# A change to a kernel

A Trainium2 kernel in Tile for eight cores. Each change is traced through the code before it is run; then its result is given, and at the end why.

## The inputs

From the reference program:

~~~python
kernel_name = 'mk_xattn_ffn_d1_seqx_r4_ccf8cf'
~~~

The reference program's inputs, by name, type and shape, before any split over the cores:

~~~text
x: bfloat16 [4, 512, 512]
ctx_1024: bfloat16 [4, 512, 256]
L0_xattn_in_proj_w: bfloat16 [512, 256]
L0_xattn_conv_w: bfloat16 [512, 4]
L0_xattn_conv_b: bfloat16 [512]
L0_xattn_x_proj_w: bfloat16 [48, 512]
L0_xattn_dt_proj_w: bfloat16 [512, 16]
L0_xattn_dt_proj_b: bfloat16 [512]
L0_xattn_A_log: bfloat16 [512, 16]
L0_xattn_D: bfloat16 [512]
L0_ffn_w_gate: bfloat16 [2048, 512]
L0_ffn_w_up: bfloat16 [2048, 512]
L0_ffn_w_down: bfloat16 [512, 2048]
~~~

## The kernel

This version passes the check below.

~~~python
import concourse.bass as bass
from concourse import mybir
F32 = mybir.dt.float32
BF = mybir.dt.bfloat16
AF = mybir.ActivationFunctionType
ALU = mybir.AluOpType
PSUM = bass.MemoryType.PSUM
P = 128
L = 512
NS = 16
CH = 128
NCH = L // CH
SEG = CH + 2
HN = 8
TOK = 64
EPS = 1e-5
GROUPS = [list(range(8))]
def input_shard_spec():
    bat = ("core_a", "core_b")
    all8 = ("core_a", "core_b", "hbm")
    return {
        "x": (bat, None, None),
        "ctx_1024": (bat, None, None),
        "L0_xattn_dt_proj_w": ("hbm", None),
        "L0_xattn_dt_proj_b": ("hbm",),
        "L0_xattn_A_log": ("hbm", None),
        "L0_xattn_D": ("hbm",),
        "L0_ffn_w_gate": (all8, None),
        "L0_ffn_w_up": (all8, None),
        "L0_ffn_w_down": (None, all8),
    }
def kernel(tc, ins, outs):
    nc = tc.nc
    V, S, G, T, SP = nc.vector, nc.scalar, nc.gpsimd, nc.tensor, nc.sync
    out = outs[0]
    from contextlib import ExitStack
    with ExitStack() as es:
        sb = es.enter_context(tc.tile_pool(name="sb", bufs=1))
        w1 = es.enter_context(tc.tile_pool(name="w1", bufs=2))
        pp = es.enter_context(tc.tile_pool(name="pp", bufs=3, space=PSUM))
        py = es.enter_context(tc.tile_pool(name="py", bufs=2, space=PSUM))
        pf = es.enter_context(tc.tile_pool(name="pf", bufs=1, space=PSUM))
        es.enter_context(tc.manual_schedule())
        pr_es = ExitStack()
        pr = pr_es.enter_context(tc.tile_pool(name="pr", bufs=1))
        def t(shape, dt, name):
            return sb.tile(shape, dt, name=name)
        def tp(shape, dt, name):
            return pr.tile(shape, dt, name=name)
        def flat(x):
            return x[:].rearrange("p a b -> p (a b)")
        wgT = t([P, 8, 4 * 256], BF, "wgT")
        wuT = t([P, 8, 4 * 256], BF, "wuT")
        wdT = t([P, 8, 2 * 512], BF, "wdT")
        wgs = t([P, 4, 256], BF, "wgs")
        wus = t([P, 4, 256], BF, "wus")
        wds = t([P, 2, 512], BF, "wds")
        xsend = [t([P, 8, 32], BF, f"xsend{c}") for c in range(NCH)]
        xrecv = [t([P, 8, 32], BF, f"xrecv{c}") for c in range(NCH)]
        osend = [t([P, 256], BF, f"osend{c}") for c in range(NCH - 1)] + [t([TOK, 512], BF, "osend_l")]
        orecv = [t([P, 8, 256], BF, f"orecv{c}") for c in range(NCH - 1)] + [t([TOK, 8, 512], BF, "orecv_l")]
        shared = [wgT[:], wuT[:], wdT[:]] + [a[:] for a in xrecv] + [a[:] for a in orecv]
        ctx_sb = tp([P, 4, 256], BF, "ctx_sb")
        W_sb = tp([P, 4, 256], BF, "W_sb")
        cw_sb = tp([P, 4, 4], BF, "cw_sb")
        cb_sb = tp([P, 4], BF, "cb_sb")
        xp_sb = tp([P, 512], BF, "xp_sb")
        dtw_sb = tp([P, 2, P], BF, "dtw_sb")
        al_sb = tp([P, 2, NS], BF, "al_sb")
        dtb_sb = tp([P, 2], BF, "dtb_sb")
        D_sb = tp([P, 2], BF, "D_sb")
        xz = tp([P, 2, L], BF, "xz")
        xc = t([P, 4, 256], BF, "xc")
        wg_sb = tp([P, 2, 512], BF, "wg_sb")
        wu_sb = tp([P, 2, 512], BF, "wu_sb")
        wd_sb = t([P, 4, 256], BF, "wd_sb")
        ctx_src = ins["ctx_1024"][0].rearrange("(lb p) d -> p lb d", p=P)
        ones = t([P, P], BF, "ones")
        onesd = t([P, P], BF, "onesd")
        ident = t([P, P], BF, "ident")
        V.memset(ones[:], 1.0)
        G.affine_select(
            out=ident[:], in_=ones[:], compare_op=ALU.is_equal, fill=0.0, base=0,
            pattern=[[-1, P]], channel_multiplier=1,
        )
        G.memset(xp_sb[:], 0.0)
        G.memset(dtw_sb[:], 0.0)
        S.preload_act_table_set("exp_and_others")
        SP.dma_start(out=W_sb[:], in_=ins["L0_xattn_in_proj_w"][:, :].rearrange("(et p) d -> p et d", p=P))
        SP.dma_start(out=cw_sb[:], in_=ins["L0_xattn_conv_w"][:, :].rearrange("(et p) k -> p et k", p=P))
        SP.dma_start(out=ctx_sb[:], in_=ctx_src)
        SP.dma_start(out=al_sb[:], in_=ins["L0_xattn_A_log"][:, :].rearrange("(et p) n -> p et n", p=P))
        SP.dma_start(out=wg_sb[:], in_=ins["L0_ffn_w_gate"][:, :].rearrange("(hb p) d -> p hb d", p=P))
        SP.dma_start(out=xp_sb[0:48, :], in_=ins["L0_xattn_x_proj_w"][:, :])
        SP.dma_start(out=cb_sb[:], in_=ins["L0_xattn_conv_b"][:].rearrange("(et p) -> p et", p=P))
        SP.dma_start(out=dtw_sb[:, :, 0:16], in_=ins["L0_xattn_dt_proj_w"][:, :].rearrange("(et p) r -> p et r", p=P))
        SP.dma_start(out=dtb_sb[:], in_=ins["L0_xattn_dt_proj_b"][:].rearrange("(et p) -> p et", p=P))
        hs = SP.snap(SP.partition_id() % 2)
        SP.dma_start(
            out=xz[:], in_=ins["x"][0][bass.ds(hs * 256, 256), :].rearrange("(et p) l -> p et l", p=P)
        )
        hv = V.snap(V.partition_id() % 2)
        SP.dma_start(out=wu_sb[:], in_=ins["L0_ffn_w_up"][:, :].rearrange("(hb p) d -> p hb d", p=P))
        SP.dma_start(out=wd_sb[:], in_=ins["L0_ffn_w_down"][:, :].rearrange("(db p) h -> p db h", p=P))
        SP.dma_start(out=D_sb[:], in_=ins["L0_xattn_D"][:].rearrange("(et p) -> p et", p=P))
        SP.dma_start(
            out=xc[:], in_=ins["x"][0][:, bass.ds(hs * 256, 256)].rearrange("(lb p) e -> p lb e", p=P)
        )
        nsem = 3 + 2 * NCH
        cc = es.enter_context(tc.collective(replica_groups=GROUPS, shared_outs=shared, sems=nsem))
        sems = list(cc.sems)
        def bcast(dst, src, sem, **kw):
            inc = cc.remote_dma_broadcast_einops(dst, src, remote_sem=sem, **kw)
            cc.wait_inc(sem, inc, acquire=[dst])
        V.memset(onesd[:], 1.0 / 512.0)
        epst = t([P, 1], F32, "epst")
        V.memset(epst[:], EPS)
        nonesd = t([P, P], BF, "nonesd")
        V.memset(nonesd[:], -1.0 / 512.0)
        xin = tp([P, 4, 3 + L], BF, "xin")
        V.memset(xin[:, :, 0:3], 0.0)
        NAB = 4
        abuf = [t([P, HN, SEG], F32, f"abuf{i}") for i in range(NAB)]
        bbuf = [t([P, HN, SEG], BF, f"bbuf{i}") for i in range(NAB)]
        for i in range(NAB):
            G.memset(abuf[i][:, :, 0:2], 0.0)
            G.memset(bbuf[i][:, :, 0:2], 0.0)
        mhalf = t([P, 2], F32, "mhalf")
        G.memset(mhalf[:], -0.5)
        nb = [0]
        slots = [(pp, "pro"), (pp, "pro"), (pp, "pro"), (py, "y"), (py, "y"), (pf, "g"), (pf, "u"), (pf, "o")]
        def bank(shape, dt):
            pool, tag = slots[nb[0] % 8]
            nb[0] += 1
            return pool.tile(shape, dt, name="bk_" + tag, tag=tag)
        def transposes(blocks, ncols=1024):
            ps = bank([P, ncols], BF)
            for i, blk in enumerate(blocks):
                T.transpose(ps[:, i * P:(i + 1) * P], blk, ident[:])
            return ps
        ctxT = tp([P, 2, L], BF, "ctxT")
        WT = tp([P, 2, 512], BF, "WT")
        diagw = tp([P, 4, 4, P], BF, "diagw")
        xpT = tp([P, 4, P], BF, "xpT")
        dtT = tp([P, 256], BF, "dtT")
        u = t([P, 4, L], BF, "u")
        xdbl = t([P, L], BF, "xdbl")
        delta = t([P, 2, L], F32, "delta")
        du = t([P, 2, L], BF, "du")
        uown = t([P, 2, L], BF, "uown")
        Bbc = t([P, NCH, NS, CH], BF, "Bbc")
        Cbc = t([P, NCH, NS, CH], BF, "Cbc")
        bc_dram = nc.dram_tensor("bc_dram", [NCH, 32, CH], BF)
        HL = 256
        wps = bank([P, P], F32)
        for i in range(26):
            T.matmul(wps[:], ones[:], ones[:], start=True, stop=True)
        for e2 in range(2):
            ps = transposes([W_sb[:, et, db * P:(db + 1) * P] for db in range(2) for et in (2 * e2, 2 * e2 + 1)], 512)
            dst, src = WT[:, :, e2 * 256:e2 * 256 + 256], ps[:].rearrange("p (a b) -> p a b", a=2)
            if e2 == 0:
                S.copy(dst, src)
            else:
                V.tensor_copy(dst, src)
        for lh in range(2):
            ps = transposes([ctx_sb[:, lb, db * P:(db + 1) * P] for db in range(2) for lb in range(2 * lh, 2 * lh + 2)], 512)
            dst, src = ctxT[:, :, lh * 256:lh * 256 + 256], ps[:].rearrange("p (a b) -> p a b", a=2)
            if lh == 1:
                S.copy(dst, src)
            else:
                V.tensor_copy(dst, src)
        def taps(eng, et):
            for k in range(4):
                eng.tensor_scalar(diagw[:, et, k, :], ident[:], cw_sb[:, et, k:k + 1], None, ALU.mult)
        taps(V, 0)
        taps(V, 1)
        taps(G, 3)
        aexp = t([P, 2, NS], F32, "aexp")
        Aneg = t([P, 2, NS], F32, "Aneg")
        S.activation(aexp[:], al_sb[:], AF.Exp)
        G.tensor_scalar(Aneg[:], aexp[:], -1.0, None, ALU.mult)
        def inproj(l0):
            for e2 in range(2):
                ps = bank([P, 2, HL], F32)
                for e in range(2):
                    et = 2 * e2 + e
                    for db in range(2):
                        T.matmul(ps[:, e, :], WT[:, db, et * P:(et + 1) * P], ctxT[:, db, l0:l0 + HL], start=db == 0, stop=db == 1)
                dst = xin[:, 2 * e2:2 * e2 + 2, 3 + l0:3 + l0 + HL]
                if e2 == 0:
                    S.copy(dst, ps[:])
                else:
                    V.tensor_copy(dst, ps[:])
        cb_f = t([P, 4], F32, "cb_f")
        def conv(l0, e2):
            ps = bank([P, 2, HL], F32)
            for e in range(2):
                et = 2 * e2 + e
                for k in range(4):
                    T.matmul(ps[:, e, :], diagw[:, et, k, :], xin[:, et, l0 + k:l0 + k + HL], start=k == 0, stop=k == 3)
            for e in range(2):
                et = 2 * e2 + e
                S.activation(u[:, et, l0:l0 + HL], ps[:, e, :], AF.Silu, bias=cb_f[:, et:et + 1])
        inproj(0)
        taps(V, 2)
        inproj(256)
        S.preload_act_table_set("silu_and_others")
        V.tensor_copy(cb_f[:], cb_sb[:])
        ps = transposes([wg_sb[:, hb, db * P:(db + 1) * P] for db in range(4) for hb in range(2)])
        V.tensor_copy(flat(wgs), ps[:])
        bcast(wgT[:], flat(wgs), sems[0], repeat="R p f -> S p R f")
        ps = transposes([xp_sb[:, et * P:(et + 1) * P] for et in range(4)], 512)
        V.tensor_copy(flat(xpT), ps[:])
        ps = transposes([dtw_sb[:, et, :] for et in range(2)], 256)
        V.tensor_copy(dtT[:], ps[:])
        st = t([P, 2, 6], F32, "st")
        mv = t([P, 2, 2], F32, "mv")
        for et in range(2):
            V.bn_stats(st[:, et, :], xz[:, et, :])
        for et in range(2):
            V.bn_aggr(mv[:, et, :], st[:, et, :])
        ve = t([P, 2], F32, "ve")
        rstd = t([P, 2], F32, "rstd")
        V.tensor_scalar(ve[:], mv[:, :, 1], EPS, None, ALU.add)
        G.tensor_tensor(rstd[:], ve[:], mhalf[:, 0:2], ALU.pow)
        zt = tp([P, 2, L], BF, "zt")
        sz = t([P, 2, L], BF, "sz")
        dtb_f = t([P, 2], F32, "dtb_f")
        V.tensor_copy(dtb_f[:], dtb_sb[:])
        conv(0, 0)
        conv(0, 1)
        conv(256, 0)
        def xproj(l0):
            ps = bank([P, HL], F32)
            for et in range(4):
                T.matmul(ps[:], xpT[:, et, :], u[:, et, l0:l0 + HL], start=et == 0, stop=et == 3)
            V.tensor_copy(xdbl[:, l0:l0 + HL], ps[:])
        def bounce(src, c0):
            SP.dma_start(
                out=bc_dram[c0:c0 + 2, :, :].rearrange("c n l -> n c l"), in_=src.rearrange("n (c l) -> n c l", c=2),
            )
        def dtproj(l0):
            ps = bank([P, 2, HL], F32)
            for et in range(2):
                T.matmul(ps[:, et, :], dtT[:, et * P:(et + 1) * P], xdbl[:, l0:l0 + HL], start=True, stop=True)
            return ps
        def softplus(ps, l0):
            for et in range(2):
                S.activation(delta[:, et, l0:l0 + HL], ps[:, et, :], AF.Softplus, bias=dtb_f[:, et:et + 1])
        def own(l0):
            V.tensor_copy(uown[:, :, l0:l0 + HL], u[:, bass.ds(hv * 2, 2), l0:l0 + HL])
        def mkdu(l0):
            V.tensor_tensor(du[:, :, l0:l0 + HL], delta[:, :, l0:l0 + HL], uown[:, :, l0:l0 + HL], ALU.mult)
        def load_bc(c, which):
            if which == 0:
                SP.dma_start(out=Bbc[:, c, :, :], in_=bc_dram[c, 0:16, :].partition_broadcast(P))
            else:
                SP.dma_start(out=Cbc[:, c, :, :], in_=bc_dram[c, 16:32, :].partition_broadcast(P))
        for et in range(2):
            V.tensor_scalar(zt[:, et, :], xz[:, et, :], mv[:, et, 0:1], rstd[:, et:et + 1], ALU.subtract, ALU.mult)
        xproj(0)
        bounce(xdbl[16:48, 0:256], 0)
        load_bc(0, 0)
        load_bc(0, 1)
        load_bc(1, 0)
        load_bc(1, 1)
        S.activation(flat(sz), flat(zt), AF.Silu)
        conv(256, 1)
        S.preload_act_table_set("softplus")
        pe0 = dtproj(0)
        xproj(256)
        pe1 = dtproj(256)
        softplus(pe0, 0)
        softplus(pe1, 256)
        S.preload_act_table_set("exp_and_others")
        own(0)
        own(256)
        mkdu(0)
        def exps(g):
            c, et, hf = g // 4, (g % 4) // 2, g % 2
            a = abuf[g % NAB]
            for n in range(HN):
                S.activation(
                    a[:, n, 2:], delta[:, et, c * CH:(c + 1) * CH], AF.Exp, scale=Aneg[:, et, hf * HN + n:hf * HN + n + 1]
                )
        def bmul(g):
            c, et, hf = g // 4, (g % 4) // 2, g % 2
            b = bbuf[g % NAB]
            dus = du[:, et, c * CH:(c + 1) * CH]
            V.tensor_tensor(
                b[:, :, 2:], dus.unsqueeze(1).to_broadcast([P, HN, CH]), Bbc[:, c, hf * HN:(hf + 1) * HN, :], ALU.mult,
            )
        exps(0)
        exps(1)
        ps = transposes([wu_sb[:, hb, db * P:(db + 1) * P] for db in range(4) for hb in range(2)])
        V.tensor_copy(flat(wus), ps[:])
        ps = transposes([wd_sb[:, db, hb * P:(hb + 1) * P] for hb in range(2) for db in range(4)])
        V.tensor_copy(flat(wds), ps[:])
        bcast(wuT[:], flat(wus), sems[1], repeat="R p f -> S p R f")
        bcast(wdT[:], flat(wds), sems[2], repeat="R p f -> S p R f")
        mkdu(256)
        bmul(0)
        bmul(1)
        xT = t([P, 2, L], BF, "xT")
        xd2 = t([P, HL], BF, "xd2")
        diagD = t([P, 2, P], BF, "diagD")
        wgv = wgT[:].rearrange("p r (d h) -> p r d h", d=4)
        wuv = wuT[:].rearrange("p r (d h) -> p r d h", d=4)
        wdv = wdT[:].rearrange("p r (h d) -> p r h d", h=2)
        def rest():
            ps = transposes([xc[:, lb, et * P:(et + 1) * P] for et in range(2) for lb in range(4)])
            V.tensor_copy(flat(xT), ps[:])
            for et in range(2):
                V.tensor_scalar(diagD[:, et, :], ident[:], D_sb[:, et:et + 1], None, ALU.mult)
            G.tensor_copy(xd2[:], xdbl[:, 256:512])
            bounce(xd2[16:48, :], 2)
            for c in (2, 3):
                load_bc(c, 0)
                load_bc(c, 1)
            yield
        pr_es.close()
        wk = es.enter_context(tc.tile_pool(name="wk", bufs=2, reuse_waits="tile"))
        def centred(r):
            def rt(i):
                return r[:].rearrange("p (b i) t -> p b i t", i=2).rearrange("p b h (e t) -> p b (h e) t", e=2)[:, :, i, :]
            xcp = pp.tile([P, 4, 4, 16], F32, name="xcp", tag="pro")
            T.matmul(xcp[:], ident[:], flat(r), start=True, stop=False)
            for j in range(4):
                T.matmul(xcp[:], nonesd[:], rt(j).unsqueeze(2).to_broadcast([P, 4, 4, 16]), start=False, stop=j == 3)
            return xcp
        def flat3(x):
            return x[:].rearrange("p a b c -> p (a b c)")
        def squares(xcp):
            sq = wk.tile([P, 4, TOK], BF, name="sq", tag="sq")
            S.activation(sq[:].rearrange("p d (b t) -> p b d t", b=4), xcp[:], AF.Square)
            xcn = wk.tile([P, 4, 4, 16], BF, name="xcn", tag="xcn")
            S.copy(flat3(xcn), flat3(xcp))
            return sq, xcn
        def proj(ps, wv, xn, blocks):
            for i, H in enumerate(blocks):
                for d in range(4):
                    T.matmul(ps[:, i, :], wv[:, H // 2, d, (H % 2) * P:(H % 2 + 1) * P], xn[:, :, d, :], start=d == 0, stop=d == 3)
        def down(o, gt, blocks, first, last):
            for i, H in enumerate(blocks):
                for d in range(4):
                    T.matmul(
                        o[:, :, d, :], wdv[:, H // 2, H % 2, d * P:(d + 1) * P], gt[:, i * TOK:(i + 1) * TOK],
                        start=False, stop=last and d == 3 and i == len(blocks) - 1,
                    )
        def residual(o, r):
            T.matmul(o[:], ident[:], flat(r), start=True, stop=False)
        def ffn(c):
            xcp = centred(xrecv[c])
            yield
            sq, xcn = squares(xcp)
            var = pp.tile([P, TOK], F32, name="var", tag="pro")
            for i in range(4):
                T.matmul(var[0:TOK, 0:1], sq[:, i, :], onesd[:, 0:1], start=i == 0, stop=i == 3)
            yield
            vee = wk.tile([TOK, 1], F32, name="vee", tag="vee")
            V.tensor_scalar(vee[:], var[0:TOK, 0:1], EPS, None, ALU.add)
            yield
            rs = wk.tile([TOK, 1], F32, name="rs", tag="rs")
            G.tensor_tensor(rs[:], vee[:], mhalf[0:TOK, 0:1], ALU.pow)
            dg = wk.tile([TOK, TOK], BF, name="dg", tag="dg")
            G.tensor_scalar(dg[:], ident[0:TOK, 0:TOK], rs[:, 0:1], None, ALU.mult)
            yield
            rb = pp.tile([P, TOK], F32, name="rb", tag="pro")
            T.matmul(rb[:], ones[0:TOK, :], dg[:], start=True, stop=True)
            xn = wk.tile([P, 4, 4, 16], BF, name="xn", tag="xn")
            V.tensor_tensor(xn[:], xcn[:], rb[:].rearrange("p (b t) -> p b t", b=4).unsqueeze(2).to_broadcast([P, 4, 4, 16]), ALU.mult)
            gts = []
            o = None
            for q in range(2):
                blocks = range(8 * q, 8 * q + 8)
                g = pf.tile([P, 8, TOK], F32, name="g", tag="g")
                proj(g, wgv, xn, blocks)
                yield
                up = pf.tile([P, 8, TOK], F32, name="up", tag="u")
                proj(up, wuv, xn, blocks)
                th = wk.tile([P, 8 * TOK], BF, name="fth", tag="fth")
                S.activation(th[:], flat(g), AF.Tanh, scale=0.5)
                yield
                uc = wk.tile([P, 8 * TOK], BF, name="uc", tag="uc")
                S.activation(uc[:], flat(up), AF.Copy, scale=0.5)
                sg = wk.tile([P, 8 * TOK], BF, name="sg", tag="sg")
                V.scalar_tensor_tensor(sg[:], th[:], 1.0, flat(g), ALU.add, ALU.mult)
                gt = wk.tile([P, 8 * TOK], BF, name="gated", tag="gated")
                G.tensor_tensor(gt[:], sg[:], uc[:], ALU.mult)
                gts.append(gt)
            o = pf.tile([P, 4, 4, 16], F32, name="o", tag="o")
            residual(o, xrecv[c])
            down(o, gts[0], range(8), True, False)
            yield
            down(o, gts[1], range(8, 16), False, True)
            yield
            x3 = wk.tile([P, 4, TOK], BF, name="x3", tag="x3")
            for h in range(2):
                S.copy(
                    x3[:, h::2, :].rearrange("p e (b t) -> p e b t", b=4), o[:, :, 2 * h:2 * h + 2, :].rearrange("p b e t -> p e b t"),
                )
            tr = pp.tile([P, 256], BF, name="tr", tag="pro")
            for q in range(2):
                T.transpose(tr[:, q * P:(q + 1) * P], x3[:, 2 * q:2 * q + 2, :].rearrange("p a k -> p (a k)"), ident[:])
            yield
            S.copy(osend[c][:], tr[:])
            bcast(orecv[c][:], osend[c][:], sems[3 + NCH + c], repeat="R p f -> S p R f")
            for k in range(2):
                for b in range(4):
                    SP.dma_start(
                        out=out[b, c * CH:(c + 1) * CH, :].rearrange("(R t) (k d) -> t R k d", t=16, k=2)[:, :, k, :],
                        in_=orecv[c][k * 64 + b * 16:k * 64 + b * 16 + 16, :, :],
                    )
        def ffn_last(c):
            S.preload_act_table_set("natural_log_exp_and_others")
            xcp = centred(xrecv[c])
            yield
            sq, xcn = squares(xcp)
            var = pp.tile([P, TOK], F32, name="var", tag="pro")
            for i in range(4):
                T.matmul(var[:], onesd[:], sq[:, i, :], start=i == 0, stop=i == 3)
            lv = wk.tile([P, TOK], F32, name="lv", tag="lv", bufs=1)
            S.activation(lv[:], var[:], AF.Ln, bias=epst[:, 0:1])
            rs = wk.tile([P, TOK], F32, name="rsl", tag="rsl", bufs=1)
            S.activation(rs[:], lv[:], AF.Exp, scale=-0.5)
            S.preload_act_table_set("silu_and_others")
            xn = wk.tile([P, 4, 4, 16], BF, name="xn", tag="xn")
            V.tensor_tensor(xn[:], xcn[:], rs[:].rearrange("p (b t) -> p b t", b=4).unsqueeze(2).to_broadcast([P, 4, 4, 16]), ALU.mult)
            yield
            o = pf.tile([P, 4, 4, 16], F32, name="o", tag="o")
            residual(o, xrecv[c])
            gts = []
            for q in range(4):
                blocks = range(4 * q, 4 * q + 4)
                g = pf.tile([P, 4, TOK], F32, name="g", tag="g") if q % 2 == 0 else py.tile([P, 4, TOK], F32, name="gy", tag="y")
                proj(g, wgv, xn, blocks)
                up = pf.tile([P, 4, TOK], F32, name="up", tag="u") if q % 2 == 0 else py.tile([P, 4, TOK], F32, name="uy", tag="y")
                proj(up, wuv, xn, blocks)
                sg = wk.tile([P, 4 * TOK], BF, name="sgl", tag="sgl")
                S.activation(sg[:], flat(g), AF.Silu)
                gt = wk.tile([P, 4 * TOK], BF, name="gtl", tag="gtl", bufs=4)
                V.tensor_tensor(gt[:], sg[:], flat(up), ALU.mult)
                gts.append(gt)
                if q >= 1:
                    down(o, gts[q - 1], range(4 * q - 4, 4 * q), q == 1, False)
            down(o, gts[3], range(12, 16), False, True)
            x3 = wk.tile([P, 4, TOK], BF, name="x3", tag="x3")
            xv = x3[:].rearrange("p d (b t) -> p d b t", b=4)
            ov = o[:].rearrange("p b d t -> p d b t")
            S.copy(xv[:, 0:2], ov[:, 0:2])
            V.tensor_copy(xv[:, 2:4], ov[:, 2:4])
            tr = pp.tile([P, 512], BF, name="tr", tag="pro")
            for d in range(4):
                T.transpose(tr[0:TOK, d * P:(d + 1) * P], x3[:, d, :], ident[:])
            S.copy(osend[c][:, 0:256], tr[0:TOK, 0:256])
            V.tensor_copy(osend[c][:, 256:512], tr[0:TOK, 256:512])
            bcast(orecv[c][:], osend[c][:], sems[3 + NCH + c], repeat="R p f -> S p R f")
            for b in range(4):
                eng = S if b % 2 else SP
                eng.dma_start(
                    out=out[b, c * CH:(c + 1) * CH, :].rearrange("(R t) d -> t R d", t=16),
                    in_=orecv[c][b * 16:b * 16 + 16, :, :],
                )
            yield
        NB = NCH * 4
        live = [rest()]
        def step(n=1):
            for gen in list(live):
                for _ in range(n):
                    if next(gen, "end") == "end":
                        live.remove(gen)
                        break
        hcs = {}
        ys = {}
        def scan(g):
            c, et, hf = g // 4, (g % 4) // 2, g % 2
            a, b = abuf[g % NAB], bbuf[g % NAB]
            h = wk.tile([P, HN, SEG], BF, name="h", tag="h", bufs=4)
            V.tensor_tensor_scan(
                h[:].rearrange("p n s -> p (n s)"), a[:].rearrange("p n s -> p (n s)"),
                b[:].rearrange("p n s -> p (n s)"), 0.0, ALU.mult, ALU.add,
            )
            hc = wk.tile([P, HN, CH], BF, name="hc", tag="hc", bufs=3)
            eng = V if g % 4 == 3 else G
            eng.tensor_tensor(hc[:], h[:, :, 2:], Cbc[:, c, hf * HN:(hf + 1) * HN, :], ALU.mult)
            hcs[g] = hc
            if c < NCH - 1:
                G.tensor_copy(b[:, :, 1], h[:, :, SEG - 1])
        def accum(g):
            c, et, hf = g // 4, (g % 4) // 2, g % 2
            l0, l1 = c * CH, (c + 1) * CH
            if hf == 0:
                ys[g // 2] = py.tile([P, CH], F32, name="y", tag="y")
            y = ys[g // 2]
            if hf == 0:
                T.matmul(y[:], diagD[:, et, :], uown[:, et, l0:l1], start=True, stop=False)
            hc = hcs.pop(g)
            for n in range(HN):
                T.matmul(y[:], ident[:], hc[:, n, :], start=False, stop=(hf == 1 and n == HN - 1))
        def gate(g):
            c, et, hf = g // 4, (g % 4) // 2, g % 2
            l0, l1 = c * CH, (c + 1) * CH
            y = ys.pop(g // 2)
            gt = wk.tile([P, CH], BF, name="gt", tag="gt")
            V.tensor_tensor(gt[:], y[:], sz[:, et, l0:l1], ALU.mult)
            V.tensor_tensor(
                xsend[c][:].rearrange("p s (e t) -> p s e t", e=2)[:, :, et, :],
                gt[:].rearrange("p (s t) -> p s t", s=8),
                xT[:, et, l0:l1].rearrange("p (s t) -> p s t", s=8), ALU.add,
            )
            if et == 1:
                bcast(xrecv[c][:], xsend[c][:], sems[3 + c], rearrange="R p S f -> S p R f")
                if c < NCH - 1:
                    start[g + 2] = ffn(c)
        start = {}
        for g in range(NB):
            if g + 2 < NB:
                exps(g + 2)
            step()
            scan(g)
            if g in start:
                live.append(start.pop(g))
            step()
            if g >= 1:
                accum(g - 1)
            if g % 4 == 3:
                gate(g - 2)
            if g % 4 == 0 and g > 0:
                gate(g - 1)
            if g + 2 < NB:
                bmul(g + 2)
        accum(NB - 1)
        gate(NB - 1)
        f2, f3 = live[-1], ffn_last(NCH - 1)
        while len(live) > 1:
            step()
        next(f2)
        next(f2)
        next(f2)
        next(f2, None)
        next(f3)
        next(f2, None)
        next(f3)
        for _ in f2:
            pass
        for _ in f3:
            pass
~~~

## The check

Each version is built for the chip and then run in the instruction-level simulator with its race detector on. The run must end, and the outputs must be finite and agree with the reference within bounds. A version can fail by a data race, a semaphore race, a deadlock, NaN or inf, wrong values, a read of memory that it has not written, or a refusal by the build. The simulator fills memory that was never written with NaN and refuses most reads of bytes that still belong to an earlier tile. Tile gives a tile its slot at its first write; tiles of one tag take their slots in the order in which the code first writes them, while other ready work may be reordered; a deadlock over slots is found when the kernel is built.

## Change 1, to the kernel above

~~~diff
--- before.py
+++ after.py
@@ -37,7 +37,7 @@
     with ExitStack() as es:
         sb = es.enter_context(tc.tile_pool(name="sb", bufs=1))
         w1 = es.enter_context(tc.tile_pool(name="w1", bufs=2))
-        pp = es.enter_context(tc.tile_pool(name="pp", bufs=3, space=PSUM))
+        pp = es.enter_context(tc.tile_pool(name="pp", bufs=2, space=PSUM))
         py = es.enter_context(tc.tile_pool(name="py", bufs=2, space=PSUM))
         pf = es.enter_context(tc.tile_pool(name="pf", bufs=1, space=PSUM))
         es.enter_context(tc.manual_schedule())
@@ -68,7 +68,7 @@
         dtw_sb = tp([P, 2, P], BF, "dtw_sb")
         al_sb = tp([P, 2, NS], BF, "al_sb")
         dtb_sb = tp([P, 2], BF, "dtb_sb")
-        D_sb = tp([P, 2], BF, "D_sb")
+        D_sb = t([P, 2], BF, "D_sb")
         xz = tp([P, 2, L], BF, "xz")
         xc = t([P, 4, 256], BF, "xc")
         wg_sb = tp([P, 2, 512], BF, "wg_sb")
@@ -128,11 +128,11 @@
         mhalf = t([P, 2], F32, "mhalf")
         G.memset(mhalf[:], -0.5)
         nb = [0]
-        slots = [(pp, "pro"), (pp, "pro"), (pp, "pro"), (py, "y"), (py, "y"), (pf, "g"), (pf, "u"), (pf, "o")]
+        slots = [(pp, "pro"), (pp, "pro"), (py, "y"), (py, "y"), (pf, "g"), (pf, "g"), (pf, "u"), (pf, "o")]
         def bank(shape, dt):
             pool, tag = slots[nb[0] % 8]
             nb[0] += 1
-            return pool.tile(shape, dt, name="bk_" + tag, tag=tag)
+            return pool.tile(shape, dt, name="bk_" + tag, tag=tag, bufs=2 if tag == "g" else None)
         def transposes(blocks, ncols=1024):
             ps = bank([P, ncols], BF)
             for i, blk in enumerate(blocks):
@@ -302,7 +302,7 @@
         bmul(0)
         bmul(1)
         xT = t([P, 2, L], BF, "xT")
-        xd2 = t([P, HL], BF, "xd2")
+        xd2 = t([P, 2, CH], BF, "xd2")
         diagD = t([P, 2, P], BF, "diagD")
         wgv = wgT[:].rearrange("p r (d h) -> p r d h", d=4)
         wuv = wuT[:].rearrange("p r (d h) -> p r d h", d=4)
@@ -312,12 +312,11 @@
             V.tensor_copy(flat(xT), ps[:])
             for et in range(2):
                 V.tensor_scalar(diagD[:, et, :], ident[:], D_sb[:, et:et + 1], None, ALU.mult)
-            G.tensor_copy(xd2[:], xdbl[:, 256:512])
-            bounce(xd2[16:48, :], 2)
-            for c in (2, 3):
-                load_bc(c, 0)
-                load_bc(c, 1)
-            yield
+        def late_bc(c):
+            G.tensor_copy(xd2[:, c % 2, :], xdbl[:, c * CH:(c + 1) * CH])
+            SP.dma_start(out=bc_dram[c, :, :], in_=xd2[16:48, c % 2, :])
+            load_bc(c, 0)
+            load_bc(c, 1)
         pr_es.close()
         wk = es.enter_context(tc.tile_pool(name="wk", bufs=2, reuse_waits="tile"))
         def centred(r):
@@ -349,17 +348,19 @@
                     )
         def residual(o, r):
             T.matmul(o[:], ident[:], flat(r), start=True, stop=False)
+        def gbuf():
+            return pf.tile([P, 8, TOK], F32, name="g", tag="g", bufs=2)
         def ffn(c):
             xcp = centred(xrecv[c])
             yield
             sq, xcn = squares(xcp)
+            yield
             var = pp.tile([P, TOK], F32, name="var", tag="pro")
             for i in range(4):
                 T.matmul(var[0:TOK, 0:1], sq[:, i, :], onesd[:, 0:1], start=i == 0, stop=i == 3)
             yield
             vee = wk.tile([TOK, 1], F32, name="vee", tag="vee")
             V.tensor_scalar(vee[:], var[0:TOK, 0:1], EPS, None, ALU.add)
-            yield
             rs = wk.tile([TOK, 1], F32, name="rs", tag="rs")
             G.tensor_tensor(rs[:], vee[:], mhalf[0:TOK, 0:1], ALU.pow)
             dg = wk.tile([TOK, TOK], BF, name="dg", tag="dg")
@@ -369,30 +370,45 @@
             T.matmul(rb[:], ones[0:TOK, :], dg[:], start=True, stop=True)
             xn = wk.tile([P, 4, 4, 16], BF, name="xn", tag="xn")
             V.tensor_tensor(xn[:], xcn[:], rb[:].rearrange("p (b t) -> p b t", b=4).unsqueeze(2).to_broadcast([P, 4, 4, 16]), ALU.mult)
-            gts = []
-            o = None
-            for q in range(2):
-                blocks = range(8 * q, 8 * q + 8)
-                g = pf.tile([P, 8, TOK], F32, name="g", tag="g")
-                proj(g, wgv, xn, blocks)
-                yield
-                up = pf.tile([P, 8, TOK], F32, name="up", tag="u")
-                proj(up, wuv, xn, blocks)
+            g0 = gbuf()
+            proj(g0, wgv, xn, range(8))
+            u0 = pf.tile([P, 8, TOK], F32, name="up", tag="u")
+            proj(u0, wuv, xn, range(8))
+            yield
+            g1 = gbuf()
+            proj(g1, wgv, xn, range(8, 16))
+            yield
+            def act(g, up):
                 th = wk.tile([P, 8 * TOK], BF, name="fth", tag="fth")
                 S.activation(th[:], flat(g), AF.Tanh, scale=0.5)
-                yield
                 uc = wk.tile([P, 8 * TOK], BF, name="uc", tag="uc")
                 S.activation(uc[:], flat(up), AF.Copy, scale=0.5)
+                return th, uc
+            def silu(th, g):
                 sg = wk.tile([P, 8 * TOK], BF, name="sg", tag="sg")
                 V.scalar_tensor_tensor(sg[:], th[:], 1.0, flat(g), ALU.add, ALU.mult)
+                return sg
+            def mul(sg, uc):
                 gt = wk.tile([P, 8 * TOK], BF, name="gated", tag="gated")
                 G.tensor_tensor(gt[:], sg[:], uc[:], ALU.mult)
-                gts.append(gt)
+                return gt
+            th0, uc0 = act(g0, u0)
+            yield
+            sg0 = silu(th0, g0)
+            u1 = pf.tile([P, 8, TOK], F32, name="up", tag="u")
+            proj(u1, wuv, xn, range(8, 16))
+            yield
+            gt0 = mul(sg0, uc0)
+            th1, uc1 = act(g1, u1)
+            yield
+            sg1 = silu(th1, g1)
             o = pf.tile([P, 4, 4, 16], F32, name="o", tag="o")
             residual(o, xrecv[c])
-            down(o, gts[0], range(8), True, False)
-            yield
-            down(o, gts[1], range(8, 16), False, True)
+            down(o, gt0, range(8), True, False)
+            yield
+            gt1 = mul(sg1, uc1)
+            yield
+            down(o, gt1, range(8, 16), False, True)
             yield
             x3 = wk.tile([P, 4, TOK], BF, name="x3", tag="x3")
             for h in range(2):
@@ -411,6 +427,8 @@
                         out=out[b, c * CH:(c + 1) * CH, :].rearrange("(R t) (k d) -> t R k d", t=16, k=2)[:, :, k, :],
                         in_=orecv[c][k * 64 + b * 16:k * 64 + b * 16 + 16, :, :],
                     )
+            yield
+        STAGES = ["5B", "6A", "6B", "7A", "7B", "8B", "9A", "9B", "10A", "10B", "11A", "11B", "12B", "13A"]
         def ffn_last(c):
             S.preload_act_table_set("natural_log_exp_and_others")
             xcp = centred(xrecv[c])
@@ -432,7 +450,7 @@
             gts = []
             for q in range(4):
                 blocks = range(4 * q, 4 * q + 4)
-                g = pf.tile([P, 4, TOK], F32, name="g", tag="g") if q % 2 == 0 else py.tile([P, 4, TOK], F32, name="gy", tag="y")
+                g = pf.tile([P, 4, TOK], F32, name="g", tag="g", bufs=2) if q % 2 == 0 else py.tile([P, 4, TOK], F32, name="gy", tag="y")
                 proj(g, wgv, xn, blocks)
                 up = pf.tile([P, 4, TOK], F32, name="up", tag="u") if q % 2 == 0 else py.tile([P, 4, TOK], F32, name="uy", tag="y")
                 proj(up, wuv, xn, blocks)
@@ -463,13 +481,20 @@
                 )
             yield
         NB = NCH * 4
-        live = [rest()]
-        def step(n=1):
-            for gen in list(live):
-                for _ in range(n):
-                    if next(gen, "end") == "end":
-                        live.remove(gen)
-                        break
+        plan = {"0A": [iter([rest()])], "1A": [], "4B": [], "6B": []}
+        plan = {}
+        def at(stage, fn):
+            plan.setdefault(stage, []).append(fn)
+        at("0B", rest)
+        at("1A", lambda: late_bc(2))
+        at("6A", lambda: late_bc(3))
+        ffns = [ffn(c) for c in range(NCH - 1)]
+        for c in range(NCH - 1):
+            for stage in STAGES:
+                at(f"{int(stage[:-1]) + 4 * c}{stage[-1]}", lambda c=c: next(ffns[c]))
+        def run(stage):
+            for fn in plan.pop(stage, []):
+                fn()
         hcs = {}
         ys = {}
         def scan(g):
@@ -481,7 +506,7 @@
                 b[:].rearrange("p n s -> p (n s)"), 0.0, ALU.mult, ALU.add,
             )
             hc = wk.tile([P, HN, CH], BF, name="hc", tag="hc", bufs=3)
-            eng = V if g % 4 == 3 else G
+            eng = V if g == NB - 1 else G
             eng.tensor_tensor(hc[:], h[:, :, 2:], Cbc[:, c, hf * HN:(hf + 1) * HN, :], ALU.mult)
             hcs[g] = hc
             if c < NCH - 1:
@@ -510,38 +535,29 @@
             )
             if et == 1:
                 bcast(xrecv[c][:], xsend[c][:], sems[3 + c], rearrange="R p S f -> S p R f")
-                if c < NCH - 1:
-                    start[g + 2] = ffn(c)
-        start = {}
         for g in range(NB):
+            run(f"{g}A")
             if g + 2 < NB:
                 exps(g + 2)
-            step()
             scan(g)
-            if g in start:
-                live.append(start.pop(g))
-            step()
             if g >= 1:
                 accum(g - 1)
-            if g % 4 == 3:
-                gate(g - 2)
-            if g % 4 == 0 and g > 0:
-                gate(g - 1)
+                if g % 2 == 0:
+                    gate(g - 1)
+            run(f"{g}B")
             if g + 2 < NB:
                 bmul(g + 2)
         accum(NB - 1)
         gate(NB - 1)
-        f2, f3 = live[-1], ffn_last(NCH - 1)
-        while len(live) > 1:
-            step()
-        next(f2)
-        next(f2)
-        next(f2)
-        next(f2, None)
+        f3 = ffn_last(NCH - 1)
+        for stage in ("16A", "16B", "17A", "17B", "18A"):
+            run(stage)
         next(f3)
-        next(f2, None)
+        run("18B")
+        run("19A")
         next(f3)
-        for _ in f2:
-            pass
+        for stage in ("19B", "20B", "21A"):
+            run(stage)
         for _ in f3:
             pass
+        assert not plan, plan
~~~

### Trace

1. The diff in order.
 - `pp` goes from 3 to 2 PSUM buffers.
 - `D_sb` moves from pool `pr` to pool `sb`.
 - `slots` and `bank` are redrawn, and tag "g" takes bufs=2.
 - `xd2` becomes [P,2,128].
 - `rest` loses its DMA part and its `yield`; `late_bc(c)` takes over that part.
 - `gbuf` is new.
 - `ffn` is split anew around tags g, u, o and the wk tags.
 - `STAGES` is new, and `ffn_last` takes "g" with bufs=2.
 - `plan`, `at` and `run` replace `live` and `step`.
 - `hc` runs on G except for g=15.
 - `gate` moves to even g, `start` goes, and the tail is rewritten.

2. PSUM banks. pp has 2, py has 2, and pf has g 2, u 1, o 1, which makes 8 of 8. Every "g" allocation (`bank`, `gbuf`, `ffn_last`) names bufs=2. The widest tiles, among them [P,1024] BF, [P,2,256] F32 and [P,8,TOK] F32, are 2048 bytes each, so each is one bank. This fits.

3. Prologue banks, by `nb`. wps 0, W 1-2, ctx 3-4, inproj 5-8, wg 9, xp 10, dtw 11, conv 12-14, xproj(0) 15, conv 16, pe0 17, xproj(256) 18, pe1 19, wu 20, wd 21. Only pe0 stays live past the next allocations: 17%8=1 is pro, 18 and 19 are y. pe0 has its own slot, and pe1 shares y with an xproj tile that is read before pe1 is allocated. No tile here waits for a later reader.

4. `plan = {"0A": [iter([rest()])], ...}`. Does this do something? `rest` has no `yield` left, so it is a plain function and its body runs at this line. The dictionary is then replaced by `{}`, and `at("0B", rest)` runs the body again after scan(0). The two runs take banks 22 (u) and 23 (o), each read at once. Both write `xT` and `diagD` with the same values. The first readers are accum(0) at g=1 and gate(1) at g=2, after both runs. The double run is waste, not a fault.

5. Reads after `pr_es.close()`. The second `rest` follows scan(0), which has written wk tiles `h` and `hc` over pr's space. What does it read? `xc`, `ident` and `D_sb`: the first two were made with `t`, and `D_sb` is now too. `late_bc` reads `xdbl`, also `t`. `wd_sb` is `t`, and `wu_sb` was read before the close. So nothing still needed lies in the reused bytes; the move of `D_sb` is what makes the later second run sound.

6. `late_bc`. c=2 at 1A copies xdbl[:,256:384] to xd2[:,0]; c=3 at 6A copies [384:512] to xd2[:,1]. The DMA carries partitions 16:48, [32,128], to `bc_dram[c,:,:]`, also [32,128]. Are rows loaded in time? bmul(8) is called at g=6 and bmul(12) at g=10; scan(8) and scan(12) read Cbc later still. The write and loads of one c stand in order in the code, and dependencies on them are generated as for `bounce`. The Trainium skill page on DMA says the same queue does not order such a pair and a completion wait is needed; the framework supplies that wait, and the kernel text writes none for this pair.

7. Gates. At even g, `accum(g - 1)` then `gate(g - 1)`: g=2 gives y[0] closed by accum(1) with hf=1, n=7. g=4 gives gate(3), et=1, and sends xsend[0]; both its halves (et 0 at g=2, et 1 at g=4) are written. g=8 sends 1, g=12 sends 2, gate(15) sends 3. gate(13) comes at g=14, before it. ffn(0) starts at 5B, ffn(1) at 9B, ffn(2) at 13B, each after its broadcast. One y is live at a time.

8. Count of `ffn` yields: centred, squares, var, vee/rs/dg, rb+g0+u0, g1, act0, silu0+u1, gt0+act1, silu1+o, gt1, down, x3+tr, send. That is 14 yields and 14 STAGES, so no `next` raises StopIteration. For c=2 the stages are 13B, 14A, 14B, 15A, 15B, 16B, 17A, 17B, 18A, 18B, 19A, 19B, 20B, 21A. For c=1 the last two are 16B and 17A. The loop runs 0A..15B and the tail names 16A through 21A with every one of these, so `assert not plan` holds.

9. Slot cycles: does a tile need a slot whose holder is read only later in the code?
 - g: g0 7B→9B, g1 8B→10B, next g0 at 11B. Two buffers suffice.
 - u: u0 7B→9A, u1 9B→10A, next 11B.
 - o: 10B→12B, next 14B.
 - pro: xcp 5B→6A, var 6B→7A, rb inside 7B, tr 12B→13A. With the next chunk shifted by 4, xcp' 9B→10A, var' 10B→11A, rb' 11B; at most one or two are live.
 - wk: xn 7B→9B, next 11B. uc0 9A→10A is read by `mul` before uc1 is allocated. sg, gated and fth hold at most two.
 - hc: at most two of three.
 All hold.

10. Tail. First `next(f3)` holds xcp3 in pro. 18B allocates o for c=2 and 19A only multiplies. Second `next(f3)` reads xcp3, then takes var. 19B, 20B (x3 reads o, tr) and 21A finish c=2. Only then does f3 ask for o, g, u and y; y holders are gone with gate(15). Each y pair gy, uy is read before q=3 asks again. No cycle.

11. ACT tables. Between the preload for ln/exp and the Ln, stages 18B and 19A issue no ScalarE function; Tanh of c=2 is at 18A, before the preload. Copies after the silu preload are in every set, by the Trainium skill page on ScalarE.

12. PSUM accumulation. `residual` starts o's bank and two `down` calls add with start=False. No other tile shares that bank meanwhile, so, by the Trainium skill page on PSUM, no other `first_mm` clears its bits. Is g0 read by S (Tanh) and V together? Same-bank accesses of two engines within a tensor are serialized by the framework.

13. Engines of moved operations. `hc` on G reads SBUF tiles h and Cbc only; `gt` on G reads sg and uc, both SBUF. The carry copy into b[:,:,1] for g is on G and precedes scan(g+4); bmul writes columns 2 and up. Legal and ordered.

14. SBUF. sb is about 162 KiB and the larger of wk and pr about 28 KiB, near 190 of 208. `D_sb` adds tens of bytes. Ample.

15. Forecast. The riskiest new access is the second `rest` reading `D_sb` after wk tiles have been written over pr; `D_sb = t(...)` closes it. Next is the loss of one pro bank, closed by the lifetimes of step 9. No fault was found, so a pass is expected.

Verdict before the run: it passes the check (chance of passing: 88 in 100).

### Result

The version passed the check.

## Why change 1 passed

A near version deadlocked:

~~~text
concourse.bass_interp.DeadlockException: Deadlock detected!
Core 0, ins I-475, BassTilePoolBoundary (release boundary of pool pr) from kernel.py::320 deadlocked waiting for instruction I-514, InstTensorScalarPtr from kernel.py::314 to complete in instruction I-475
Core 0, ins I-475, BassTilePoolBoundary (release boundary of pool pr) from kernel.py::320 deadlocked waiting for instruction I-515, InstTensorScalarPtr from kernel.py::314 to complete in instruction I-475
Core 0, ins I-475, BassTilePoolBoundary (release boundary of pool pr) from kernel.py::320 deadlocked waiting for instruction I-1951, BassTileRelease from test.py::544 to start in instruction I-475
[cut]
~~~

From that version to this one:

~~~diff
--- before.py
+++ after.py
@@ -69,5 +69,5 @@
         al_sb = tp([P, 2, NS], BF, "al_sb")
         dtb_sb = tp([P, 2], BF, "dtb_sb")
-        D_sb = tp([P, 2], BF, "D_sb")
+        D_sb = t([P, 2], BF, "D_sb")
         xz = tp([P, 2, L], BF, "xz")
         xc = t([P, 4, 256], BF, "xc")
~~~

The change could most easily have broken at `pr_es.close()`. `rest` has no `yield` left, so its body runs twice, both times after the close. The first run is at `plan = {"0A": [iter([rest()])], ...}`. The second comes from `at("0B", rest)`, after `scan(0)`. Each run reads `D_sb[:, et:et + 1]` in the two `V.tensor_scalar` calls for `diagD`. `scan(0)` has by then first written the wk tiles `h` and `hc`, which take the space of `pr`. `D_sb = t([P, 2], BF, "D_sb")` keeps these reads out of `pr`; `xc` and `ident` are made with `t` too.

The near version differs in that line alone. Its release boundary of pool pr, I-475, waits for I-514 and I-515, InstTensorScalarPtr, and for the release I-1951. These are likely the second run's two `diagD` instructions and the release of `D_sb`. The pool cannot be released before its last reader, and that reader stands behind `scan(0)` on the in-order Vector queue, whose output needs the released space. The rule comes from the message and the code.

In the earlier passing kernel `D_sb` was also in `pr` and also read after the close. There the first `step()` ran `rest` before `scan(0)`, so no wk tile had yet been written.

On a chip. No chip run of this version is shown, and a pass in the simulator leaves that open.

The trace in hindsight. The forecast was right. Step 5 decided it: it placed the second `rest` after `scan(0)` and closed the read by the move of `D_sb`. It put the danger as reused bytes; the near version's run shows a build-order cycle at the pool boundary instead.

Step 14 is false in "the larger of wk and pr about 28 KiB": wk comes to 31,232 bytes, 30.5 KiB, and pr to about 27. Its "about 162 KiB" for sb is slightly high, since the tiles made with `t` sum to about 160. The total is near 191 of 208 KiB.

Recounted and right: banks 0 to 23, 14 yields against 14 stages, and the lifetimes of steps 9 and 10. Step 6 inferred the DMA waits around `bc_dram` from the framework; the pass settles that for the simulator, along with the loss of one pro bank.

To carry over. Under `manual_schedule`, when a generator becomes a plain function or moves in a schedule, list each call of it after a pool's close, and check that nothing it uses from the closed pool stands, on an in-order queue, behind the first write to a tile of the pool that takes the space.
